# A change to a kernel

A Trainium2 kernel in Tile for eight cores. Each change is traced through the code before it is run; then its result is given, and at the end why.

## The inputs

From the reference program:

~~~python
kernel_name = 'mk_decoder_postln_d1_seqx_r4_af434f'
~~~

The reference program's inputs, by name, type and shape, before any split over the cores:

~~~text
x: bfloat16 [8, 256, 512]
ctx_512: bfloat16 [8, 256, 128]
L0_attn_w_in: bfloat16 [2048, 512]
L0_attn_w_out: bfloat16 [512, 1024]
L0_attn_conv_w: bfloat16 [1024, 1, 4]
L0_attn_conv_b: bfloat16 [1024]
L0_attn_D: bfloat16 [1024]
L0_xattn_Wq: bfloat16 [512, 512]
L0_xattn_Wkv_expand: bfloat16 [1024, 128]
L0_xattn_Wout: bfloat16 [512, 512]
L0_ffn_W_router: bfloat16 [512, 8]
L0_ffn_We_gate: bfloat16 [8, 512, 352]
L0_ffn_We_up: bfloat16 [8, 512, 352]
L0_ffn_We_down: bfloat16 [8, 352, 512]
L0_ffn_Ws_gate: bfloat16 [512, 704]
L0_ffn_Ws_up: bfloat16 [512, 704]
L0_ffn_Ws_down: bfloat16 [704, 512]
~~~

## The kernel

This version passes the check below.

~~~python
import random
from concourse.kernels.custom_comms.operand import get_peer_info
from concourse.libnrt import ArmIdentity
import concourse.bass as bass
import concourse.tile as tile
from concourse import mybir
from concourse.masks import make_identity
from concourse.libnrt import PhysicalAddress
from concourse.replica_groups import get_dma_mask_from_physical, logical_to_physical_core_id
BF = mybir.dt.bfloat16
F32 = mybir.dt.float32
ACT = mybir.ActivationFunctionType
ALU = mybir.AluOpType
AX = mybir.AxisListType
NEG = -1.0e30
EVERY = 14.8
CAP = 56
START = 11.9
SEED, ODDS = 323, 0.03
LIMIT = 0x42600000
def input_shard_spec():
    b = ("core_a", "core_b", "hbm")
    h, ab = "hbm", ("core_a", "core_b")
    return {"x": (b, None, None), "ctx_512": (b, None, None), "L0_attn_w_out": (None, b), "L0_attn_D": (b,),
            "L0_xattn_Wq": (h, ab), "L0_xattn_Wout": (h, ab), "L0_xattn_Wkv_expand": (b, None)}
def is_ap(x):
    return hasattr(x, "tensor") and hasattr(x, "free_size")
class Lane:
    def __init__(self, board, engine, kind):
        self.board, self.engine, self.kind, self.free = board, engine, kind, 0.0
    def __getattr__(self, name):
        f = getattr(self.engine, name)
        if name in ("dma_start", "remote_dma"):
            return f
        def call(*a, **k):
            aps = [x for x in list(a) + list(k.values()) if is_ap(x)]
            out = k["out"] if "out" in k else aps[0]
            self.board.note(self, name, out, [x for x in aps if x is not out], k)
            return f(*a, **k)
        return call
    def cost(self, name, out, ins, k):
        n = max(x.free_size() for x in [out] + ins)
        psum = any("PSUM" in str(x.space) for x in [out] + ins)
        half = all("bfloat16" in str(x.dtype) for x in [out] + ins)
        scal = sum(1 for x in ins if x.free_size() == 1 and n > 1)
        if self.kind == "act":
            return n / 1200.0 + (0.051 if psum else 0.093) + 0.093 * scal
        if self.kind == "pool":
            return 0.505 if k.get("op") == ALU.pow else n / 500.0 + 0.08 if name == "tensor_tensor" else n / 980.0 + 0.05
        wide = any(s == 0 for x in ins for s, c in list(x.ap)[1:] if c > 1)
        fast = half and name in ("tensor_copy", "tensor_tensor", "tensor_scalar") and not wide and not (psum and name == "tensor_tensor")
        return n / (1920.0 if fast else 960.0) + (0.12 if name == "reciprocal" else 0.065) + (0.0 if fast else 0.05) * scal
class Board:
    def __init__(self, pe):
        self.pe, self.now, self.keys, self.posted, self.ready, self.last, self.aside = pe, 0.0, {}, [], {}, 0.0, False
        self.slots, self.read, self.gate, self.count = [], {}, {}, {}
        self.turn = random.Random(SEED)
    def note(self, lane, name, out, ins, k):
        start = max([lane.free] + [self.ready.get(x.tensor.name, 0.0) for x in ins])
        lane.free = start + lane.cost(name, out, ins, k)
        self.ready[out.tensor.name] = lane.free + 0.13
        for x in ins:
            self.read[x.tensor.name] = lane.free + 0.13
        if not self.aside:
            self.last = max(self.last, lane.free + 0.13)
    def slot(self, tile):
        name = tile.tensor.name
        if len(self.slots) == 8:
            old = min(self.slots, key=lambda n: self.read.get(n, 1e9))
            self.slots.remove(old)
            self.gate[name] = self.read.get(old, 0.0)
        self.slots.append(name)
    def step(self, o, ins, cols, rows, share):
        self.now = max([self.now, self.gate.get(o.tensor.name, 0.0)] + [self.ready.get(x.tensor.name, 0.0) for x in ins])
        k = int((self.now + START) / 3.4133)
        busy = [self.count.get(k - i, 4096.0 if k - i < 4 else 0.0) > 3060 for i in (1, 2)]
        ns = 0.8333 if not busy[0] else 0.4167 if not busy[1] or k == 4 else 0.5128
        cost = max(cols, 48) * ns * 0.001 / share
        self.count[k] = self.count.get(k, 0.0) + cols * rows / 128.0
        self.now += cost
        self.ready[o.tensor.name] = self.now + 0.19
    def matmul(self, o, lhsT, rhs, **kw):
        rows = lhsT.shape[0]
        self.step(o, [lhsT, rhs], o.free_size(), rows, 4 if rows == 32 else 2 if o.shape[0] == 64 else 1)
        self.pe.matmul(o, lhsT, rhs, **kw)
    def transpose(self, o, i, ident):
        self.step(o, [i], o.free_size(), 128, 1)
        self.pe.transpose(o, i, ident)
    def post(self, key):
        self.posted.append(key)
    def at(self, *xs):
        return "side", max([x if isinstance(x, float) else self.ready.get(x.tensor.name, 0.0) for x in xs])
    def spawn(self, chain):
        self.live.append([0.0, None, chain, True])
    def run(self, *chains):
        live = self.live = [[0.0, None, c, False] for c in chains]
        while live:
            for c in live:
                if c[1] in self.keys:
                    c[0], c[1] = max(c[0], self.keys[c[1]]), None
            can = [c for c in live if c[1] is None]
            assert can, [c[1] for c in live]
            side = [c for c in can if c[3] and c[0] <= self.now]
            order = sorted(side, key=lambda c: c[0]) if side else sorted(can, key=lambda c: max(c[0], self.now))
            best = order[0]
            if len(order) > 1 and order[1][0] <= self.now and self.turn.random() < ODDS:
                best = order[1]
            if not side:
                self.now = max(self.now, best[0])
            self.last = best[0]
            try:
                y = next(best[2])
            except StopIteration:
                live.remove(best)
                y = None
            done = max(self.last, best[0] if best[3] else self.now)
            for key in self.posted:
                self.keys[key] = done
            self.posted = []
            best[3] = False
            if isinstance(y, tuple):
                if y[0] == "on":
                    best[1] = y[1]
                else:
                    best[0], best[3] = max(best[0], y[1]), y[0] == "side"
            else:
                best[0] = done if y is None else self.now + y
def kernel(tc, ins, outs):
    nc = tc.nc
    out = outs[0]
    D = nc.sync
    T = Board(nc.tensor)
    V, S, G = Lane(T, nc.vector, "dve"), Lane(T, nc.scalar, "act"), Lane(T, nc.gpsimd, "pool")
    E = mybir.EngineType
    with tc.sbuf_pool(name="w", bufs=1) as wp, tc.sbuf_pool(name="a", bufs=1) as ap_, \
            tc.sbuf_pool(name="r", bufs=4) as rp, tc.psum_pool(name="ps", bufs=8) as pp, \
            tc.manual_schedule(engines={E.PE, E.Activation, E.DVE, E.SP, E.Pool}):
        def ps(shape, dtype=F32):
            t = pp.tile(shape, dtype, name="ps", tag="ps")
            T.slot(t[:])
            return t
        def evac(o, i, key=None):
            key = key or ("evac", o.tensor.name, o.offset)
            def chain():
                yield T.at(i)
                a, v = (max(e.free, T.now) + e.cost("tensor_copy", o, [i], {}) for e in (S, V))
                if a < v:
                    S.copy(o, i)
                else:
                    V.tensor_copy(o, i)
                T.post(key)
            T.spawn(chain())
            return "on", key
        zero = wp.tile([128, 512], BF, name="zero", tag="SG")
        V.memset(zero[:], 0.0)
        idle = ps([128, 512])
        for i in range(6):
            nc.tensor.matmul(idle[:], zero[:, 0:128], zero[:], start=True, stop=True, skip_group_check=True)
        ident = wp.tile([128, 128], BF, name="ident")
        make_identity(nc, ident[:])
        x_sb = ap_.tile([128, 2, 512], BF, name="x_sb")
        D.dma_start(out=x_sb[:], in_=ins["x"][0].rearrange("(t p) c -> p t c", p=128))
        win_n = wp.tile([128, 16, 512], BF, name="win_n", tag="A")
        win_src = ins["L0_attn_w_in"].rearrange("(k p) c -> p k c", p=128)
        def load_win(q, i):
            q.dma_start(out=win_n[:, 2 * i:2 * i + 2, :], in_=win_src[:, 2 * i:2 * i + 2, :])
        load_win(S, 0)
        load_win(D, 1)
        load_win(S, 4)
        wo_s = wp.tile([128, 4, 128], BF, name="wo_s")
        D.dma_start(out=wo_s[:], in_=ins["L0_attn_w_out"].rearrange("(k p) d -> p k d", p=128))
        wq_s = wp.tile([128, 2, 128], BF, name="wq_s")
        S.dma_start(out=wq_s[:], in_=ins["L0_xattn_Wq"].rearrange("(k p) d -> p k d", p=128))
        wx_s = wp.tile([128, 2, 128], BF, name="wx_s")
        D.dma_start(out=wx_s[:], in_=ins["L0_xattn_Wout"].rearrange("(k p) d -> p k d", p=128))
        wkv_s = wp.tile([128, 128], BF, name="wkv_s")
        S.dma_start(out=wkv_s[:], in_=ins["L0_xattn_Wkv_expand"][:, :])
        for i in (5, 2, 3, 6, 7):
            load_win(D, i)
        dd = wp.tile([128, 1], BF, name="dd")
        G.dma_start(out=dd[:], in_=ins["L0_attn_D"].rearrange("(p k) -> p k", k=1), allow_slow_non_contiguous=True)
        cwr = wp.tile([8, 4 * 128], BF, name="cwr")
        G.dma_start(out=cwr[:], in_=ins["L0_attn_conv_w"].rearrange("(k p) o j -> k (p o j)", p=128))
        cbr = wp.tile([8, 128], BF, name="cbr")
        G.dma_start(out=cbr[:], in_=ins["L0_attn_conv_b"].rearrange("(k p) -> k p", p=128))
        ctx_sb = ap_.tile([128, 2, 128], BF, name="ctx_sb")
        D.dma_start(out=ctx_sb[:], in_=ins["ctx_512"][0].rearrange("(t p) c -> p t c", p=128))
        mine = wp.tile([128, 1152], BF, name="mine", tag="Q1")
        wr = wp.tile([128, 4, 8], BF, name="wr")
        D.dma_start(out=wr[:], in_=ins["L0_ffn_W_router"].rearrange("(k p) e -> p k e", p=128))
        turn = wp.tile([1, 8], BF, name="turn")
        def heavy_loads():
            D.dma_start(out=turn[:], in_=mine[0:1, 0:8])
            for o, i in heavy:
                D.dma_start(out=o, in_=i)
        heavy = []
        wsg = wp.tile([128, 4, 704], BF, name="wsg")
        heavy.append((wsg[:], ins["L0_ffn_Ws_gate"].rearrange("(k p) h -> p k h", p=128)))
        wsu = wp.tile([128, 4, 704], BF, name="wsu")
        heavy.append((wsu[:], ins["L0_ffn_Ws_up"].rearrange("(k p) h -> p k h", p=128)))
        wsd = wp.tile([128, 6, 512], BF, name="wsd")
        V.memset(wsd[0:64, 5, :], 0.0)
        heavy.append((wsd[:, 0:5, :], ins["L0_ffn_Ws_down"][0:640, :].rearrange("(k p) h -> p k h", p=128)))
        heavy.append((wsd[64:128, 5, :], ins["L0_ffn_Ws_down"][640:704, :]))
        weg = wp.tile([128, 4, 2816], BF, name="weg")
        weu = wp.tile([128, 4, 2816], BF, name="weu")
        wed = wp.tile([128, 8, 3, 512], BF, name="wed", tag="A")
        wed_src = ins["L0_ffn_We_down"]
        for e in range(8):
            heavy.append((weg[:, :, 352 * e:352 * e + 352], ins["L0_ffn_We_gate"][e].rearrange("(k p) h -> p k h", p=128)))
            heavy.append((weu[:, :, 352 * e:352 * e + 352], ins["L0_ffn_We_up"][e].rearrange("(k p) h -> p k h", p=128)))
        for i in range(2):
            es = slice(4 * i, 4 * i + 4)
            for c in range(2):
                heavy.append((wed[:, es, c, :], wed_src[es, 128 * c:128 * c + 128, :].rearrange("e p c -> p e c")))
            heavy.append((wed[32:128, es, 2, :], wed_src[es, 256:352, :].rearrange("e p c -> p e c")))
        mask = wp.tile([128, 4, 128], BF, name="mask")
        G.memset(mask[:], 0.0)
        G.affine_select(out=mask[:], in_=mask[:], compare_op=ALU.is_ge, fill=NEG, base=0, pattern=[[0, 4], [-1, 128]], channel_multiplier=1)
        tri = wp.tile([128, 128], BF, name="tri")
        G.memset(tri[:], 1.0)
        G.affine_select(out=tri[:], in_=tri[:], compare_op=ALU.is_ge, fill=0.0, base=0, pattern=[[1, 128]], channel_multiplier=-1)
        iota_f = wp.tile([128, 128], F32, name="iota_f")
        G.iota(iota_f[:], pattern=[[1, 128]], base=1, channel_multiplier=0, allow_small_or_imprecise_dtypes=True)
        iota = wp.tile([128, 64], BF, name="iota")
        mhalf = wp.tile([128, 1], F32, name="mhalf")
        V.memset(mhalf[:], -0.5)
        every = wp.tile([128, 8, 1152], BF, name="every", tag="EV")
        xT = wp.tile([128, 4, 256], BF, name="xT", tag="XT")
        p = ps([128, 4, 256], BF)
        for t in range(2):
            for c in range(4):
                T.transpose(p[:, c, 128 * t:128 * t + 128], x_sb[:, t, 128 * c:128 * c + 128], ident[:])
        V.tensor_copy(xT[:, 0:2], p[:, 0:2])
        S.copy(xT[:, 2:4], p[:, 2:4])
        def own_share():
            p = ps([128, 8, 128], BF)
            p2 = ps([128, 128], BF)
            for c in range(4):
                T.transpose(p[:, c, :], wo_s[:, c, :], ident[:])
            for c in range(2):
                T.transpose(p[:, 4 + c, :], wq_s[:, c, :], ident[:])
                T.transpose(p[:, 6 + c, :], wx_s[:, c, :], ident[:])
            T.transpose(p2[:], wkv_s[:], ident[:])
            V.tensor_scalar(mine[:, 0:512], p[:, 0:4, :].rearrange("p a b -> p (a b)"), dd[:], None, op0=ALU.mult)
            S.copy(mine[:, 512:1024], p[:, 4:8, :].rearrange("p a b -> p (a b)"))
            V.tensor_copy(mine[:, 1024:1152], p2[:])
            with tc.collective(replica_groups=[list(range(8))], shared_outs=[every[:]], sems=1) as cc:
                cc.remote_dma_broadcast_einops(every[:], mine[:], remote_sem=cc.sems[0], repeat="R p f -> S p R f")
                cc.wait_inc(cc.sems[0], 16, acquire=[every[:]])
            heavy_loads()
        cw = wp.tile([128, 4, 8], F32, name="cw")
        selb = wp.tile([8, 8, 128], BF, name="selb", tag="Q2")
        sel4 = wp.tile([128, 4, 128], BF, name="sel4")
        def taps():
            p = ps([128, 4, 8], BF)
            for j in range(4):
                T.transpose(p[:, j, :], cwr[:].rearrange("k (p j) -> k p j", j=4)[:, :, j], ident[0:8, 0:8])
            V.tensor_copy(cw[:], p[:])
            V.tensor_copy(selb[:], ident[0:8, 0:8].unsqueeze(2).broadcast_to([8, 8, 128]))
            G.tensor_copy(iota[:], iota_f[:, 0:64])
            G.tensor_copy(sel4[:, :, :], ident[:, 0:4].unsqueeze(2).broadcast_to([128, 4, 128]))
            for r in range(1, 4):
                G.tensor_copy(sel4[32 * r:32 * r + 32, :, :], ident[32 * r:32 * r + 32, 32 * r:32 * r + 4].unsqueeze(2).broadcast_to([32, 4, 128]))
        diag = wp.tile([128, 8, 4, 128], BF, name="diag", tag="DG")
        def mkdiag(dt):
            for k in range(4):
                if k == 2:
                    S.activation(diag[:, dt, k, :], ident[:], ACT.Copy, scale=cw[:, k, dt:dt + 1])
                else:
                    (V if k < 2 else G).tensor_scalar(diag[:, dt, k, :], ident[:], cw[:, k, dt:dt + 1], None, op0=ALU.mult)
        winT = wp.tile([128, 4, 2048], BF, name="winT", tag="B")
        xi = [wp.tile([128, 8, 132], BF, name="xi%d" % t, tag="XI%d" % t) for t in range(2)]
        V.memset(xi[0][:, :, 0:4], 0.0)
        hT = [ap_.tile([128, 8, 128], BF, name="hT%d" % t) for t in range(2)]
        def win_T(i):
            p = ps([128, 4, 256], BF)
            for j in range(2):
                for c in range(4):
                    T.transpose(p[:, c, 128 * j:128 * j + 128], win_n[:, 2 * i + j, 128 * c:128 * c + 128], ident[:])
            evac(winT[:, :, 256 * i:256 * i + 256], p[:], ("win", i))
        def silu(z):
            w = rp.tile([128, 512], BF, name="w", tag="w", bufs=4)
            S.activation(w[:], z, ACT.Silu)
            return w
        def win_chain():
            for n, i in enumerate((0, 1, 4, 5, 2, 3, 6, 7)):
                yield ("at", 0.8 * n + (1.6 if n > 2 else 0.0))
                win_T(i)
                if n == 2:
                    yield 0.0
                    own_share()
                    yield 0.0
                    taps()
                if n > 2:
                    for j in ((0, 1, 2), (3, 4), (5,), (6,), (7,))[n - 3]:
                        mkdiag(j)
        def mixer(t):
            ts_ = slice(128 * t, 128 * t + 128)
            sg = []
            for g in (0, 2, 1, 3):
                yield ("on", ("win", 2 * g))
                p = ps([128, 4, 128])
                for j in range(4):
                    if j == 2:
                        yield ("on", ("win", 2 * g + 1))
                    o = 512 * g + 128 * j
                    for c in range(4):
                        T.matmul(p[:, j, :], winT[:, c, o:o + 128], xT[:, c, ts_], start=(c == 0), stop=(c == 3))
                    yield 0.0
                if g < 2:
                    if t == 1 and g == 0:
                        yield ("on", ("xi", 0, 1))
                        G.tensor_copy(xi[1][:, :, 0:4], xi[0][:, :, 128:132])
                    evac(xi[t][:, 4 * g:4 * g + 4, 4:132], p[:], ("xi", t, g))
                else:
                    sg.append(silu(p[:].rearrange("p a b -> p (a b)")))
            if t == 1:
                warm = rp.tile([128, 1], F32, name="warm", bufs=1)
                S.activation(warm[:], mhalf[:], ACT.Exp)
                T.post("exp")
                for i in range(4):
                    G.memset(wed[0:32, 2 * i:2 * i + 2, 2, :], 0.0)
            for g in range(2):
                yield ("on", ("xi", t, g))
                p = ps([128, 4, 128])
                T.matmul(p[:], cbr[:], selb[:, 4 * g:4 * g + 4, :], start=True, stop=False, skip_group_check=True)
                for j in range(4):
                    for k in range(4):
                        T.matmul(p[:, j, :], diag[:, 4 * g + j, k, :], xi[t][:, 4 * g + j, 1 + k:129 + k], start=False, stop=(k == 3), skip_group_check=True)
                    yield 0.0
                def gate(g, z):
                    h = hT[t][:, 4 * g:4 * g + 4, :].rearrange("p a b -> p (a b)")
                    if t == 0:
                        sc = silu(z)
                        yield T.at(sc[:], sg[g][:])
                        V.tensor_tensor(h, sc[:], sg[g][:], op=ALU.mult)
                    else:
                        yield T.at(z, S.free)
                        th = rp.tile([128, 512], F32, name="th", tag="th", bufs=2)
                        S.activation(th[:], z, ACT.Tanh, scale=0.5)
                        yield T.at(th[:], V.free)
                        w = rp.tile([128, 512], BF, name="w", tag="w", bufs=4)
                        V.scalar_tensor_tensor(w[:], th[:], 1.0, z, op0=ALU.add, op1=ALU.mult)
                        yield T.at(w[:])
                        V.scalar_tensor_tensor(h, w[:], 0.5, sg[g][:], op0=ALU.mult, op1=ALU.mult)
                    T.post(("hT", t, g))
                T.spawn(gate(g, p[:].rearrange("p a b -> p (a b)")))
            yield 0.0
            yield ("on", ("hT", t, 0))
            yield ("at", EVERY)
            p = ps([128, 512])
            T.matmul(p[:], ident[:], x_sb[:, t, :], start=True, stop=False)
            for k in range(8):
                if k == 4:
                    yield ("on", ("hT", t, 1))
                T.matmul(p[:], hT[t][:, k, :], every[:, k, 0:512], start=False, stop=(k == 7))
            yield from layernorm_split(p[:], x1h[:, t, :], x1l[:, t, :], ("x1l", t))
        ctxT = ap_.tile([128, 256], BF, name="ctxT")
        kT = ap_.tile([128, 4, 256], BF, name="kT")
        va = ap_.tile([128, 2, 16, 33], BF, name="va")
        def ctx_kv():
            yield ("at", 7.5)
            p = ps([128, 2, 128], BF)
            for t in range(2):
                T.transpose(p[:, t, :], ctx_sb[:, t, :], ident[:])
            yield evac(ctxT[:], p[:].rearrange("p a b -> p (a b)"))
            yield ("at", EVERY)
            done = []
            for i in range(2):
                p = ps([128, 2, 256])
                for j in range(2):
                    T.matmul(p[:, j, :], every[:, 2 * i + j, 1024:1152], ctxT[:], start=True, stop=True)
                done.append(evac(kT[:, 2 * i:2 * i + 2, :], p[:]))
                yield 0.0
            V.memset(va[:, :, :, 32:33], 1.0)
            for t in range(2):
                p = ps([128, 16, 32])
                T.matmul(p[:].rearrange("p a b -> p (a b)"), ctxT[:, 128 * t:128 * t + 128], every[:, 4:8, 1024:1152], start=True, stop=True)
                done.append(evac(va[:, t, :, 0:32], p[:]))
                yield 0.0
            yield from done
            T.post("kv")
        def ln_stats(v):
            st = rp.tile([128, 6], F32, name="st")
            V.bn_stats(st[:], v)
            mv = rp.tile([128, 2], F32, name="mv")
            V.bn_aggr(mv[:], st[:])
            rs = rp.tile([128, 1], F32, name="rs")
            V.tensor_scalar(rs[:], mv[:, 1:2], 1e-5, None, op0=ALU.add)
            G.tensor_tensor(rs[:], rs[:], mhalf[:], op=ALU.pow)
            return mv, rs
        def layernorm_split(v, hi, lo, key):
            yield T.at(v)
            mv, rs = ln_stats(v)
            yield T.at(rs[:])
            V.tensor_scalar(hi, v, mv[:, 0:1], rs[:], op0=ALU.subtract, op1=ALU.mult)
            done = V.free + 0.13
            nb = rp.tile([128, 1], F32, name="nb")
            V.scalar_tensor_tensor(nb[:], mv[:, 0:1], -1.0, rs[:], op0=ALU.mult, op1=ALU.mult)
            def rest():
                yield T.at(nb[:])
                y32 = rp.tile([128, 512], F32, name="y32", bufs=2)
                S.activation(y32[:], v, ACT.Identity, bias=nb[:], scale=rs[:])
                yield T.at(y32[:])
                G.tensor_tensor(lo, y32[:], hi, op=ALU.subtract)
                T.post(key)
            T.spawn(rest())
            yield ("at", done)
        def transpose_act(dst, src):
            p = ps([128, 4, 128], BF)
            for c in range(4):
                T.transpose(p[:, c, :], src[:, 128 * c:128 * c + 128], ident[:])
            yield evac(dst, p[:])
        x1h = ap_.tile([128, 2, 512], BF, name="x1h")
        x1l = ap_.tile([128, 2, 512], BF, name="x1l")
        x1T = ap_.tile([128, 2, 4, 128], BF, name="x1T")
        x2h = ap_.tile([128, 2, 512], BF, name="x2h")
        x2l = ap_.tile([128, 2, 512], BF, name="x2l")
        x2T = ap_.tile([128, 2, 4, 128], BF, name="x2T")
        x2lT = wp.tile([128, 2, 4, 128], BF, name="x2lT", tag="XT")
        pTb = wp.tile([128, 2, 16, 128], BF, name="pTb", tag="DG")
        pTa = wp.tile([128, 16, 128], BF, name="pTa", tag="C")
        isd = 1.0 / (32.0 ** 0.5)
        def attention(t):
            nk = 128 * (t + 1)
            tp = 4 if t == 0 else 2
            yield from transpose_act(x1T[:, t], x1h[:, t, :])
            qT = rp.tile([128, 4, 128], BF, name="qT", bufs=2)
            p = ps([128, 4, 128])
            for j in range(4):
                for c in range(4):
                    T.matmul(p[:, j, :], every[:, 2 * c + j // 2, 512 + 128 * (j % 2):640 + 128 * (j % 2)], x1T[:, t, c, :], start=(c == 0), stop=(c == 3))
            on_qT = evac(qT[:], p[:])
            def masked(banks):
                for r in range(4):
                    T.matmul(banks[r][:, :, nk - 128:nk], ident[:], mask[:, 0:tp, :], start=True, stop=False, skip_group_check=True)
            if t == 0:
                yield 0.0
                banks = [ps([128, tp, nk]) for r in range(4)]
                masked(banks)
            yield on_qT
            yield ("on", "kv")
            nm = rp.tile([128, 4, 32], BF, name="nm", bufs=2)
            V.memset(nm[:], 0.0)
            for t0 in range(0, 4, tp):
                if t0 or t:
                    banks = [ps([128, tp, nk]) for r in range(4)]
                    masked(banks)
                for j in range(tp):
                    for r in range(4):
                        rr = slice(32 * r, 32 * r + 32)
                        T.matmul(banks[r][:, j, :], qT[rr, t0 + j, :], kT[rr, t0 + j, 0:nk], start=False, stop=(j == tp - 1), skip_group_check=True)
                for r in range(4):
                    yield T.at(banks[r][:], V.free)
                    V.tensor_reduce(nm[:, r, t0:t0 + tp], banks[r][:], axis=AX.X, op=ALU.max, negate=True)
                yield None if t0 + tp == 4 else 0.0
            p = ps([128, 128], BF)
            T.transpose(p[:], nm[:].rearrange("p a b -> p (a b)"), ident[:])
            nmT = rp.tile([128, 128], BF, name="nmT", bufs=2)
            on_nmT = evac(nmT[:], p[:])
            yield 0.0
            pT = [pTa[:]] if t == 0 else [pTb[:, 0], pTb[:, 1]]
            for kt in range(t + 1):
                yield 0.0
                ks = slice(128 * kt, 128 * kt + 128)
                banks = [ps([128, 4, 128]) for r in range(4)]
                for j in range(4):
                    for r in range(4):
                        rr = slice(32 * r, 32 * r + 32)
                        T.matmul(banks[r][:, j, :], kT[rr, j, ks], qT[rr, j, :], start=(j == 0), stop=False, skip_group_check=True)
                yield on_nmT
                for j in range(4):
                    for r in range(4):
                        rr = slice(32 * r, 32 * r + 32)
                        T.matmul(banks[r][:, j, :], sel4[rr, j, :], nmT[rr, :], start=False, stop=(j == 3), skip_group_check=True)
                yield ("on", "exp")
                def causal(r, pr, when):
                    yield ("side", when)
                    if max(V.free, when) + 0.4 < max(G.free, when) + 0.6:
                        V.tensor_tensor(pr, pr, tri[:].unsqueeze(1).broadcast_to([128, 4, 128]), op=ALU.mult)
                    else:
                        G.affine_select(out=pr, in_=pr, compare_op=ALU.is_ge, fill=0.0, base=0, pattern=[[0, 4], [1, 128]], channel_multiplier=-1)
                    T.post(("causal", t, r))
                for r in range(4):
                    yield T.at(banks[r][:], S.free)
                    pr = pT[kt][:, 4 * r:4 * r + 4, :]
                    S.activation(pr, banks[r][:], ACT.Exp, scale=isd)
                    if kt == t:
                        T.spawn(causal(r, pr, S.free + 0.13))
            for r in range(4):
                yield ("on", ("causal", t, r))
            po = [ps([128, 8, 33]), ps([128, 8, 33])]
            for h in [4 * j + r for i in range(2) for r in range(4) for j in (2 * i, 2 * i + 1)]:
                r, j = h % 4, h // 4
                for kt in range(t + 1):
                    T.matmul(po[h // 8][:, h % 8, :], pT[kt][:, 4 * r + j, :], va[:, kt, h, :], start=(kt == 0 and h in (0, 8)), stop=(kt == t), skip_group_check=True)
            o_n = rp.tile([128, 16, 32], BF, name="o_n", bufs=2)
            rc = rp.tile([128, 16], F32, name="rc")
            for i, q in enumerate(po):
                yield T.at(q[:])
                V.reciprocal(rc[:, 8 * i:8 * i + 8], q[:, :, 32])
                V.tensor_tensor(o_n[:, 8 * i:8 * i + 8, :], q[:, :, 0:32], rc[:, 8 * i:8 * i + 8].unsqueeze(2).broadcast_to([128, 8, 32]), op=ALU.mult)
            yield
            oT = rp.tile([128, 4, 128], BF, name="oT", bufs=2)
            yield from transpose_act(oT[:], o_n[:].rearrange("p a b -> p (a b)"))
            yield ("on", ("x1l", t))
            p = ps([128, 512])
            T.matmul(p[:], ident[:], x1h[:, t, :], start=True, stop=False)
            T.matmul(p[:], ident[:], x1l[:, t, :], start=False, stop=False)
            for c in range(4):
                T.matmul(p[:], oT[:, c, :], every[:, 2 * c:2 * c + 2, 768:1024], start=False, stop=(c == 3))
            yield from layernorm_split(p[:], x2h[:, t, :], x2l[:, t, :], ("x2l", t))
            yield from transpose_act(x2T[:, t], x2h[:, t, :])
            T.post(("x2T", t))
            yield 0.0
            yield ("on", ("x2l", t))
            yield from transpose_act(x2lT[:, t], x2l[:, t, :])
        most = rp.tile([1, 1], F32, name="most", bufs=1)
        def router(t, st):
            p = ps([128, 8])
            for c in range(4):
                T.matmul(p[:], x2T[:, t, c, :], wr[:, c, :], start=(c == 0), stop=False)
            for c in range(4):
                T.matmul(p[:], x2lT[:, t, c, :], wr[:, c, :], start=False, stop=(c == 3))
            yield T.at(p[:])
            lg = p
            m8 = rp.tile([128, 8], F32, name="m8")
            V.max(m8[:], lg[:])
            mk = rp.tile([128, 8], BF, name="mk%d" % t, bufs=1)
            V.tensor_scalar(mk[:], lg[:], m8[:, 1:2], None, op0=ALU.is_ge)
            mask_done = V.free + 0.13
            ex = rp.tile([128, 8], F32, name="ex")
            V.tensor_scalar(ex[:], lg[:], m8[:, 0:1], None, op0=ALU.subtract)
            sm = rp.tile([128, 1], F32, name="sm")
            def soft():
                yield T.at(ex[:])
                S.activation(ex[:], ex[:], ACT.Exp, accum_out=sm[:])
                T.post(("ex", t))
            T.spawn(soft())
            yield ("at", mask_done)
            p = ps([128, 8])
            T.matmul(p[:], tri[:], mk[:], start=True, stop=True)
            pos = rp.tile([128, 8], BF, name="pos%d" % t, bufs=1)
            yield T.at(p[:])
            V.tensor_tensor(pos[:], p[:], mk[:], op=ALU.mult)
            P = rp.tile([128, 8, CAP], BF, name="P", bufs=2)
            V.tensor_tensor(P[:], iota[:, 0:CAP].unsqueeze(1).broadcast_to([128, 8, CAP]), pos[:].unsqueeze(2).broadcast_to([128, 8, CAP]), op=ALU.is_equal)
            cmb = rp.tile([128, 8], BF, name="cmb%d" % t, bufs=1)
            Pc = rp.tile([128, 8, 64], BF, name="Pc", bufs=2)
            G.memset(Pc[:, :, CAP:64], 0.0)
            def weighted():
                yield ("on", ("ex", t))
                yield T.at(sm[:])
                V.reciprocal(sm[:], sm[:])
                V.scalar_tensor_tensor(cmb[:], ex[:], sm[:], mk[:], op0=ALU.mult, op1=ALU.mult)
                yield T.at(cmb[:])
                G.tensor_tensor(Pc[:, :, 0:CAP], P[:], cmb[:].unsqueeze(2).broadcast_to([128, 8, CAP]), op=ALU.mult)
                T.post(("Pc", t))
            T.spawn(weighted())
            st["P"], st["Pc"], st["mk"], st["pos"], st["cmb"] = P, Pc, mk, pos, cmb
            T.post(("P", t))
            yield 0.0
            if t == 1:
                p = ps([1, 16])
                T.matmul(p[:, 0:8], tri[:, 127:128], s0["mk"][:], start=True, stop=False, skip_group_check=True)
                T.matmul(p[:, 8:16], tri[:, 127:128], mk[:], start=False, stop=True, skip_group_check=True)
                T.aside = True
                V.tensor_reduce(most[:], p[:], axis=AX.X, op=ALU.max)
                T.aside = False
                T.post("most")
            yield
        def second_pass(acc, scr, banks):
            v, a, pe = nc.vector, nc.scalar, nc.tensor
            flat = scr[:].rearrange("p a b -> p (a b)")
            at = [0]
            def part(n):
                at[0] += n
                return flat[:, at[0] - n:at[0]]
            wg, wu, wd = part(1408), part(1408), part(1536)
            P, Pc, PcT, Xg, hr, Y = part(128), part(128), part(128), part(512), part(384), part(512)
            th, w = part(768).bitcast(F32), part(384)
            late, share = part(2).bitcast(F32), part(2).bitcast(F32)
            b0, b1 = banks
            with tc.For_i(0, 8, 1) as e:
                v.tensor_copy(wg.rearrange("p (c h) -> p c h", c=4), weg[:, :, bass.ds(e * 352, 352)])
                a.copy(wu.rearrange("p (c h) -> p c h", c=4), weu[:, :, bass.ds(e * 352, 352)])
                v.tensor_copy(wd, wed[:].rearrange("p e k c -> p (e k c)")[:, bass.ds(e * 1536, 1536)])
                for t, st in enumerate((s0, s1)):
                    v.tensor_scalar(late, st["pos"][:, bass.ds(e, 1)], float(-CAP), None, op0=ALU.add)
                    v.tensor_copy(share, st["cmb"][:, bass.ds(e, 1)])
                    v.tensor_scalar(P, iota_f[:], late, None, op0=ALU.is_equal)
                    v.tensor_scalar(Pc, P, share, None, op0=ALU.mult)
                    for c in range(4):
                        pe.matmul(b0[:, 128 * c:128 * c + 128], x2h[:, t, 128 * c:128 * c + 128], P, start=True, stop=True, skip_group_check=True)
                    a.copy(Xg, b0[:])
                    pe.transpose(b1[:, 0:64].bitcast(BF), Pc, ident[:])
                    v.tensor_copy(PcT, b1[:, 0:64].bitcast(BF))
                    for wx, p in ((wg, b0), (wu, b1)):
                        for k in range(3):
                            for c in range(4):
                                o = 352 * c + min(128 * k, 224)
                                pe.matmul(p[:, 128 * k:128 * k + 128], wx[:, o:o + 128], Xg[:, 128 * c:128 * c + 128], start=(c == 0), stop=(c == 3), skip_group_check=True)
                    a.activation(th, b0[:, 0:384], ACT.Tanh, scale=0.5)
                    v.scalar_tensor_tensor(w, th, 1.0, b0[:, 0:384], op0=ALU.add, op1=ALU.mult)
                    v.scalar_tensor_tensor(hr, w, 0.5, b1[:, 0:384], op0=ALU.mult, op1=ALU.mult)
                    for k in range(3):
                        pe.matmul(b0[:], hr[:, 128 * k:128 * k + 128], wd[:, 512 * k:512 * k + 512], start=(k == 0), stop=(k == 2), skip_group_check=True)
                    a.copy(Y, b0[:])
                    pe.matmul(acc[t][:], PcT, Y, start=False, stop=False, skip_group_check=True)
        def silu_mul(dst, pg, pu, n, key):
            def chain():
                yield T.at(pg, S.free)
                th = rp.tile([128] + n, F32, name="th", tag="th", bufs=2)
                S.activation(th[:], pg, ACT.Tanh, scale=0.5)
                yield T.at(th[:], V.free)
                w = rp.tile([128] + n, BF, name="w", tag="w", bufs=4)
                V.scalar_tensor_tensor(w[:], th[:], 1.0, pg, op0=ALU.add, op1=ALU.mult)
                yield T.at(w[:], pu)
                V.scalar_tensor_tensor(dst, w[:], 0.5, pu, op0=ALU.mult, op1=ALU.mult)
                T.post(key)
            T.spawn(chain())
        def shared(t, st):
            yield ("on", ("x2T", t))
            hs = hs_all[:, t]
            st["hs"] = hs
            for g in range(2):
                pg, pu = ps([128, 3, 128]), ps([128, 3, 128])
                for w, p in ((wsg, pg), (wsu, pu)):
                    for j in range(3):
                        o = min(128 * (3 * g + j), 576)
                        for c in range(4):
                            T.matmul(p[:, j, :], w[:, c, o:o + 128], x2T[:, t, c, :], start=(c == 0), stop=(c == 3))
                    yield 0.0
                silu_mul(hs[:, 3 * g:3 * g + 3, :].rearrange("p a b -> p (a b)"), pg[:].rearrange("p a b -> p (a b)"), pu[:].rearrange("p a b -> p (a b)"), [384], ("hs", t, g))
        def experts(t, st):
            P, Pc = st["P"], st["Pc"]
            Xg = wp.tile([128, 4, 8 * CAP], BF, name="Xg", tag="SG")
            on_Xg = []
            for c in range(4):
                p = ps([128, 8 * CAP])
                T.matmul(p[:], x2h[:, t, 128 * c:128 * c + 128], P[:].rearrange("p e s -> p (e s)"), start=True, stop=True)
                on_Xg.append(evac(Xg[:, c, :], p[:]))
                yield 0.0
            yield ("on", ("Pc", t))
            PcT = rp.tile([128, 4, 128], BF, name="PcT", bufs=2)
            yield from transpose_act(PcT[:], Pc[:].rearrange("p e s -> p (e s)"))
            yield from on_Xg
            hr = wp.tile([128, 8, 3, 64], BF, name="hr", tag="Q1")
            G.memset(hr[:, :, :, CAP:64], 0.0)
            for i in range(4):
                pg, pu = ps([128, 2, 3, CAP]), ps([128, 2, 3, CAP])
                for w, p in ((weg, pg), (weu, pu)):
                    for j in range(2):
                        e = 2 * i + j
                        yield ("at", 21.5 + 2.3 * e)
                        for k in range(3):
                            o = 352 * e + min(128 * k, 224)
                            for c in range(4):
                                T.matmul(p[:, j, k, :], w[:, c, o:o + 128], Xg[:, c, CAP * e:CAP * e + CAP], start=(c == 0), stop=(c == 3))
                f = "p a b c -> p (a b) c"
                silu_mul(hr[:, 2 * i:2 * i + 2, :, 0:CAP].rearrange(f), pg[:].rearrange(f), pu[:].rearrange(f), [6, CAP], ("hr", t, i))
                yield 0.0
            Y = wp.tile([128, 4, 512], BF, name="Y", tag="XI0")
            on_Y = []
            for i in range(4):
                yield ("on", ("hr", t, i))
                yield ("at", 42.5 if i < 2 else 46.5)
                p = ps([128, 512])
                for k in range(3):
                    for j in range(2):
                        T.matmul(p[64 * j:64 * j + 64, :], hr[:, 2 * i + j, k, :], wed[:, 2 * i + j, k, :], start=(k == 0), stop=(k == 2), skip_group_check=True)
                on_Y.append(evac(Y[:, i, :], p[:]))
                yield 0.0
            if t == 0:
                yield ("on", "most")
                tc.mark_branch_hint_location("late", 0, engines=[E.PE, E.Activation, E.DVE, E.Pool])
                for q in range(2):
                    for g in range(2):
                        yield ("on", ("hs", q, g))
                for q, st_ in enumerate((s0, s1)):
                    p = st_["acc"] = ps([128, 512])
                    T.matmul(p[:], ident[:], x2h[:, q, :], start=True, stop=False, skip_group_check=True)
                    for k in range(6):
                        T.matmul(p[:], st_["hs"][:, k, :], wsd[:, k, :], start=False, stop=False, skip_group_check=True)
                scr = wp.tile([128, 8, 1152], BF, name="scr", tag="EV")
                spare = [ps([128, 512]) for i in range(2)]
                n = nc.values_load(most[:].bitcast(mybir.dt.int32), engines=[E.PE, E.Activation, E.DVE, E.Pool, E.SP], min_val=0, max_val=0x43000000,
                                   skip_runtime_bounds_check_because="a count of at most 128 tokens as float32 bits")
                with tc.If(n > LIMIT, preferred_fallthrough_block=True, label="late"):
                    second_pass([s0["acc"], s1["acc"]], scr, spare)
                T.post("acc")
            yield ("on", "acc")
            p = st["acc"]
            for i in range(4):
                yield on_Y[i]
                T.matmul(p[:], PcT[:, i, :], Y[:, i, :], start=False, stop=(i == 3), skip_group_check=True)
            yield T.at(p[:])
            mv, rs = ln_stats(p[:])
            yield T.at(rs[:])
            y = ap_.tile([128, 512], BF, name="y%d" % t)
            V.tensor_scalar(y[:], p[:], mv[:, 0:1], rs[:], op0=ALU.subtract, op1=ALU.mult)
            st["y"] = y
            yield
        def gather_all(t, y):
            ev = wp.tile([128, 8, 512], BF, name="ev%d" % t, tag="B")
            with tc.collective(replica_groups=[list(range(8))], shared_outs=[ev[:]], sems=1, alternate_barrier_sems=t == 1) as cc:
                for arm in tc.SwitchCoreId([E.Pool, E.SP, E.Activation] if t else [E.Pool, E.SP]):
                    rank = arm.logical % 8
                    chip = [ArmIdentity(arm // 8 * 8 + i, n=512) for i in range(8)]
                    root = next(c for c in chip if c.logical == arm.logical - rank)
                    to = get_peer_info(arm.pa, root.pa)
                    cc.remote_dma(ev[:, rank, :], y[:], remote_sem=cc.sems[0], pid=to.peer_pid, routing_id=to.peer_routing_id, dma_engine_mask=to.peer_dma_mask)
                    if rank == 0:
                        cc.wait_inc(cc.sems[0], sum(get_peer_info(c.pa, root.pa).peer_dma_mask.bit_count() for c in chip), acquire=[ev[:]])
                        for r in range(0, 8, 4):
                            (S if r and t else D).dma_start(out=out[r:r + 4, 128 * t:128 * t + 128, :].rearrange("r p c -> p r c"), in_=ev[:, r:r + 4, :])
        hs_all = wp.tile([128, 2, 6, 128], BF, name="hs", tag="Q2")
        s0, s1 = {}, {}
        def front(t, st):
            yield from mixer(t)
            yield from attention(t)
            yield from router(t, st)
        def back(t, st):
            yield ("on", ("P", t))
            yield from experts(t, st)
            if t == 0:
                gather_all(0, st["y"])
        T.run(win_chain(), front(0, s0), ctx_kv(), front(1, s1), shared(0, s0), back(0, s0), shared(1, s1), back(1, s1))
        gather_all(1, s1["y"])
~~~

## The check

Each version is built for the chip and then run in the instruction-level simulator with its race detector on. The run must end, and the outputs must be finite and agree with the reference within bounds. A version can fail by a data race, a semaphore race, a deadlock, NaN or inf, wrong values, a read of memory that it has not written, or a refusal by the build. The simulator fills memory that was never written with NaN and refuses most reads of bytes that still belong to an earlier tile. Tile gives a tile its slot at its first write; tiles of one tag take their slots in the order in which the code first writes them, while other ready work may be reordered; a deadlock over slots is found when the kernel is built.

## Change 1, to the kernel above

~~~diff
--- before.py
+++ after.py
@@ -699,22 +699,27 @@
             mv, rs = ln_stats(p[:])
             yield T.at(rs[:])
             y = ap_.tile([128, 512], BF, name="y%d" % t)
-            V.tensor_scalar(y[:], p[:], mv[:, 0:1], rs[:], op0=ALU.subtract, op1=ALU.mult)
+            for c in range(0, 512, 256 if t else 512):
+                c = slice(c, c + (256 if t else 512))
+                V.tensor_scalar(y[:, c], p[:, c], mv[:, 0:1], rs[:], op0=ALU.subtract, op1=ALU.mult)
             st["y"] = y
             yield
-        def gather_all(t, y):
+        def gather(t, y, cuts):
             ev = wp.tile([128, 8, 512], BF, name="ev%d" % t, tag="B")
-            with tc.collective(replica_groups=[list(range(8))], shared_outs=[ev[:]], sems=1, alternate_barrier_sems=t == 1) as cc:
+            parts = list(zip(cuts, cuts[1:]))
+            with tc.collective(replica_groups=[list(range(8))], shared_outs=[ev[:]], sems=len(parts), alternate_barrier_sems=t == 1) as cc:
                 for arm in tc.SwitchCoreId([E.Pool, E.SP, E.Activation] if t else [E.Pool, E.SP]):
                     rank = arm.logical % 8
                     chip = [ArmIdentity(arm // 8 * 8 + i, n=512) for i in range(8)]
                     root = next(c for c in chip if c.logical == arm.logical - rank)
                     to = get_peer_info(arm.pa, root.pa)
-                    cc.remote_dma(ev[:, rank, :], y[:], remote_sem=cc.sems[0], pid=to.peer_pid, routing_id=to.peer_routing_id, dma_engine_mask=to.peer_dma_mask)
+                    for (lo, hi), sem in zip(parts, cc.sems):
+                        cc.remote_dma(ev[:, rank, lo:hi], y[:, lo:hi], remote_sem=sem, pid=to.peer_pid, routing_id=to.peer_routing_id, dma_engine_mask=to.peer_dma_mask)
                     if rank == 0:
-                        cc.wait_inc(cc.sems[0], sum(get_peer_info(c.pa, root.pa).peer_dma_mask.bit_count() for c in chip), acquire=[ev[:]])
-                        for r in range(0, 8, 4):
-                            (S if r and t else D).dma_start(out=out[r:r + 4, 128 * t:128 * t + 128, :].rearrange("r p c -> p r c"), in_=ev[:, r:r + 4, :])
+                        total = sum(get_peer_info(c.pa, root.pa).peer_dma_mask.bit_count() for c in chip)
+                        for i, ((lo, hi), sem) in enumerate(zip(parts, cc.sems)):
+                            cc.wait_inc(sem, total, acquire=[ev[:, :, lo:hi]])
+                            (S if i else D).dma_start(out=out[:, 128 * t:128 * t + 128, lo:hi].rearrange("r p c -> p r c"), in_=ev[:, :, lo:hi])
         hs_all = wp.tile([128, 2, 6, 128], BF, name="hs", tag="Q2")
         s0, s1 = {}, {}
         def front(t, st):
@@ -725,6 +730,6 @@
             yield ("on", ("P", t))
             yield from experts(t, st)
             if t == 0:
-                gather_all(0, st["y"])
+                gather(0, st["y"], [0, 512])
         T.run(win_chain(), front(0, s0), ctx_kv(), front(1, s1), shared(0, s0), back(0, s0), shared(1, s1), back(1, s1))
-        gather_all(1, s1["y"])
+        gather(1, s1["y"], [0, 256, 512])
~~~

### Trace

1. The hunks in order.
   - The end of `experts`: the normalised write of `y` becomes a loop over column slices. It makes one pass for t = 0 and two passes of 256 columns for t = 1. It touches the PSUM tile `p`, the SBUF tile `y%d`, `mv` and `rs`.
   - `gather_all` becomes `gather(t, y, cuts)`, with `parts` pairs and `sems=len(parts)`.
   - The single `remote_dma` becomes one per part, each with its own semaphore and a column slice of `ev` and `y`.
   - On rank 0 there is one `wait_inc` and one output DMA per part. The cut runs over columns where it ran over ranks.
   - The call sites pass `[0, 512]` for t = 0 and `[0, 256, 512]` for t = 1.

2. The write of `y`. For t = 0, `range(0, 512, 512)` gives c = 0 and `slice(0, 512)`, one instruction as before. For t = 1, `range(0, 512, 256)` gives 0 and 256, so the slices are 0:256 and 256:512, and every column of `y1` is written once. The name `c` is rebound from an integer to a slice inside the body. Does this disturb the iteration? The range iterator holds its own state, and no later line of `experts` uses `c`. The nested chains do not capture it either.

3. Legality of the split write. VectorE reads fp32 from PSUM and writes bf16 to SBUF. The source offset 256 * 4 = 1024 bytes lies inside the same 2 KiB bank and is a multiple of 4; the destination offset 512 bytes is a multiple of 2. The statistics `mv` and `rs` were formed before either pass and are not altered between them, so both halves get the same mean and factor. Elementwise values do not change. Both passes read `p` on the same engine, and the accumulating matmuls into `p` precede `ln_stats(p[:])`. Tile's dependency tracking covers the second reader before any release of the bank.

4. Effect on the issue order. `Board.note` records one more instruction for t = 1, at `V.free`. Could the later finish reorder other chains so that tiles of one tag wait on each other? The added passes are issued inside a single resumption of the generator, with no yield between them, and they allocate no tile. The chain then sets `st["y"]`, yields once and ends. At most another chain's estimated time moves by a small fraction of a microsecond. The `on` keys are unchanged, and `ev0` is still made in `back(0)` while `ev1` is made after `T.run`. No slot cycle follows from this.

5. The parts. For t = 0, `cuts = [0, 512]` gives `[(0, 512)]` and `sems=1`. For t = 1, it gives `[(0, 256), (256, 512)]` and `sems=2`. `parts` is a list, so each arm of the `SwitchCoreId` loop can zip it again, and rank 0 zips it a second time for the waits. `cc.sems` was indexed before and is iterated now; no printed line makes it a one-shot iterator.

6. The sends for t = 1. Rank 0 sends `y[:, 0:256]` into `ev[:, 0, 0:256]` with sems[0], then `y[:, 256:512]` into `ev[:, 0, 256:512]` with sems[1]. Rank 3 does the same at index 3, and rank 7 at index 7. Each destination is 128 partitions by 256 bf16, which is 512 bytes per partition, and matches its source. The sixteen destination regions on the root are disjoint and together cover 8 * 512 columns. No region is written twice.

7. Can the two transfers in flight satisfy each other's wait? The Trainium skill, on DMA, warns that two DMAs sharing one semaphore can let a wait pass early, and that issue order does not give completion order. Here part 0 increments only sems[0] and part 1 only sems[1]. The root waits on each for `total`, the sum of `peer_dma_mask.bit_count()` over the eight senders. Each sender makes one transfer per semaphore with the same mask, so each semaphore receives what the old single one received. If every mask had 16 bits, the count would be 8 * 16 = 128 on each. The halved transfer keeps its 128 partitions and its `dma_engine_mask`, so the engine split is as before. Part 1 landing first does no harm: the first wait still holds until sems[0] is full, and sems[1] keeps its value.

8. The rank 0 reads. Trip 0: `cc.wait_inc(sems[0], total, acquire=[ev[:, :, 0:256]])`, then SP reads `ev[:, :, 0:256]`. Trip 1: the wait on sems[1] acquires columns 256:512, and Activation reads those. Does a read reach bytes whose wait has not been made? No: each DMA reads exactly the slice its own wait acquired, and the acquire is what Tile sees as the producer. During trip 0's read, part 1's arrivals write only columns 256:512, so they do not touch the bytes being read. The two acquires cover all of `ev`, which `shared_outs=[ev[:]]` declares.

9. Engines in the arm. For t = 0, `i` is only 0, so `D` is used, and the switch names Pool and SP. For t = 1, i = 1 picks `S`, and the switch names Activation too. Both engines may issue plain HWDGE DMAs, so no engine is used outside the switch.

10. The output DMA. `out[:, 128t:128t+128, lo:hi]` rearranged to `p r c` is 128 x 8 x 256, equal to `ev[:, :, lo:hi]`. The SBUF partition is dim 0. Runs are 512 bytes, 1024 descriptors over 16 engines, about 64 each, far below 65,535. Trips 0 and 1 write disjoint columns of all eight rows. For t = 0, one DMA moves 128 x 8 x 512, in place of two over four rows each.

11. Lifetimes. `ev0` and `ev1` keep tag `B` and their shape, so the slot is no larger. `ev1` takes the slot only after the readers of `ev0`, now one DMA in place of two. The barrier handling through `alternate_barrier_sems=t == 1` is unchanged. One semaphore is added; the total in use cannot be formed from the printed lines.

12. The riskiest new access is Activation's read of `ev[:, :, 256:512]` while two transfers per sender may finish in any order. It is closed by `cc.wait_inc(sem, total, acquire=[ev[:, :, lo:hi]])` with a separate semaphore per part. No step found a fault; the residual doubt is a builder rule on partial acquires, which no printed line shows. The forecast is that the version passes.

Verdict before the run: it passes the check (chance of passing: 91 in 100).

### Result

The version passed the check.

## Why change 1 passed

A near version read memory that it had not written, or went out of bounds:

~~~text
concourse.bass_interp.WorkerFailure: Worker process crashed during simulation: 1 (exit code 1)
Worker 1 raised RuntimeError: Attempt to read data for sbuf tensor ev0_1851 (id: 148) accessed memory that's potentially conflicting with
- winT_190 (line 272, id: 38)
~~~

From that version to this one (the hunks that bear on the fault; one other is left out):

~~~diff
--- before.py
+++ after.py
@@ -711,9 +714,11 @@
                     root = next(c for c in chip if c.logical == arm.logical - rank)
                     to = get_peer_info(arm.pa, root.pa)
-                    cc.remote_dma(ev[:, rank, 0:256], y[:, 0:256], remote_sem=cc.sems[0], pid=to.peer_pid, routing_id=to.peer_routing_id, dma_engine_mask=to.peer_dma_mask)
+                    for (lo, hi), sem in zip(parts, cc.sems):
+                        cc.remote_dma(ev[:, rank, lo:hi], y[:, lo:hi], remote_sem=sem, pid=to.peer_pid, routing_id=to.peer_routing_id, dma_engine_mask=to.peer_dma_mask)
                     if rank == 0:
-                        cc.wait_inc(cc.sems[0], sum(get_peer_info(c.pa, root.pa).peer_dma_mask.bit_count() for c in chip), acquire=[ev[:]])
-                        for r in range(0, 8, 4):
-                            (S if r and t else D).dma_start(out=out[r:r + 4, 128 * t:128 * t + 128, :].rearrange("r p c -> p r c"), in_=ev[:, r:r + 4, :])
+                        total = sum(get_peer_info(c.pa, root.pa).peer_dma_mask.bit_count() for c in chip)
+                        for i, ((lo, hi), sem) in enumerate(zip(parts, cc.sems)):
+                            cc.wait_inc(sem, total, acquire=[ev[:, :, lo:hi]])
+                            (S if i else D).dma_start(out=out[:, 128 * t:128 * t + 128, lo:hi].rearrange("r p c -> p r c"), in_=ev[:, :, lo:hi])
         hs_all = wp.tile([128, 2, 6, 128], BF, name="hs", tag="Q2")
         s0, s1 = {}, {}
@@ -726,5 +731,5 @@
             yield from experts(t, st)
             if t == 0:
-                gather_all(0, st["y"])
+                gather(0, st["y"], [0, 512])
         T.run(win_chain(), front(0, s0), ctx_kv(), front(1, s1), shared(0, s0), back(0, s0), shared(1, s1), back(1, s1))
-        gather_all(1, s1["y"])
+        gather(1, s1["y"], [0, 256, 512])
~~~

The new gather could most easily break by sending fewer columns than rank 0 reads, since `ev` shares tag "B" with the earlier `winT`. The near version shows it. It sent only `y[:, 0:256]` into `ev[:, rank, 0:256]`, while its output DMAs read `ev[:, r:r+4, :]`. Columns 256:512 of every rank were never written and still belonged to `winT`. Its message reports a read of `ev0_1851` conflicting with `winT_190`.

Here `zip(parts, cc.sems)` drives both the send and the read. For t = 0, `[0, 512]` gives one part; for t = 1, `[0, 256, 512]` gives two, and 8 ranks times 2 slices cover all 4096 columns of `ev`.

Order also holds: each output DMA reads `ev[:, :, lo:hi]`, the slice its own `acquire=` names, with a semaphore per part. `wait_inc` itself executes nothing; it makes later accesses of that slice wait for the count, so a late part 0 cannot be covered by an early part 1.

The deciding rule, that every byte an output DMA reads must have been written under the new tile, comes from the check and the message. The pass covers the simulator; a chip was not run.

The trace in hindsight. The forecast was right. Steps 6 and 8 decided it: sixteen disjoint destination regions of 128 x 256 cover `ev`, and each read matches the slice its own wait acquired. Step 7 closed the shared-count risk with one semaphore per part. Step 11 named `ev0` and `ev1` under tag `B` but left out `winT`, the older tile whose bytes the near version met; step 5's single part `(0, 512)` covers all of `ev0`, as step 6's regions cover `ev1`, and that closes the risk all the same. Steps 5, 11 and 12 rested partly on unprinted lines. The result settles that `cc.sems` can be zipped more than once, that the added semaphore fits, and that the builder accepts acquires of part of `ev`.

To carry over. When a transfer into a reused slot is cut into pieces, check that the pieces written cover every byte read later, and that each read lies inside the slice its own semaphore acquires.
